# A change to a kernel

A Trainium2 kernel in raw Bass. Each change is traced through the code before it is run; then its result is given, and at the end why.

## The inputs

From the reference program:

~~~python
kernel_name = 'mk_flamingo_gated_d2_seqx_r4_b9a48d'
~~~

The reference program's inputs, by name, type and shape:

~~~text
x: float32 [16, 112, 256]
ctx_1024: float32 [16, 375, 256]
g_xattn: float32 [2]
g_ffn: float32 [2]
L0_xattn_Wq: float32 [16, 256, 16]
L0_xattn_bq: float32 [16, 16]
L0_xattn_Wk: float32 [16, 256, 16]
L0_xattn_bk: float32 [16, 16]
L0_xattn_Wv: float32 [16, 256, 16]
L0_xattn_bv: float32 [16, 16]
L0_xattn_Wo: float32 [256, 256]
L0_xattn_bo: float32 [256]
L0_ffn_router_w: float32 [256, 14]
L0_ffn_rms_w: float32 [14, 256]
L0_ffn_w1: float32 [14, 256, 512]
L0_ffn_w2: float32 [14, 512, 256]
L0_ffn_rms_w_s: float32 [2, 256]
L0_ffn_w1_s: float32 [2, 256, 512]
L0_ffn_w2_s: float32 [2, 512, 256]
L1_xattn_Wq: float32 [256, 256]
L1_xattn_bq: float32 [256]
L1_xattn_Wk: float32 [256, 256]
L1_xattn_bk: float32 [256]
L1_xattn_Wv: float32 [256, 256]
L1_xattn_bv: float32 [256]
L1_xattn_Wo: float32 [256, 256]
L1_xattn_bo: float32 [256]
L1_ffn_router_w: float32 [4, 256]
L1_ffn_rn_g: float32 [256]
L1_ffn_rn_b: float32 [256]
L1_ffn_w1: float32 [4, 256, 512]
L1_ffn_ln_g: float32 [4, 512]
L1_ffn_ln_b: float32 [4, 512]
L1_ffn_w2: float32 [4, 512, 256]
L1_ffn_on_g: float32 [256]
L1_ffn_on_b: float32 [256]
~~~

## The kernel

This version passes the check below. Parts that the changes do not touch are left out, as marked.

~~~python
from contextlib import ExitStack
import concourse.bass as bass
from concourse import mybir
ALU = mybir.AluOpType
ACT = mybir.ActivationFunctionType
AX = mybir.AxisListType.X
F32 = mybir.dt.float32
BF16 = mybir.dt.bfloat16
U32 = mybir.dt.uint32
P = 128
B, T, D = 16, 112, 256
S, SC, C = 375, 3, 125
KD = D // P
# ... lines 14 to 18 left out
HID = 512
HM = HID // P
E0, E0S, E1 = 14, 2, 4
# ... lines 22 to 24 left out
L0_GATE_EPS, L1_GATE_EPS = 1e-9, 1e-8
NBLK = (2 * N - E0 - (2 * N - E0) % P) // P + E0
# ... lines 27 to 30 left out
def three_products(nc, out, left, right, first=True, last=True):
    steps = []
    for (lh, ll), (rh, rl) in zip(left, right):
        steps += [(lh, rh), (ll, rh), (lh, rl)]
    for i, (l, r) in enumerate(steps):
        ins = nc.tensor.matmul(out, l, r, start=first and i == 0, stop=last and i == len(steps) - 1)
    return ins
class Core:
    def __init__(self, nc, ctx):
        self.nc, self.ctx = nc, ctx
# ... lines 41 to 43 left out
        self.xT = [self.sb(f"xT_{p}", [P, KD, N], BF16) for p in ("hi", "lo")]
# ... lines 45 to 49 left out
        self.tg_f = self.sb("tg_f", [P, 2], F32)
        self.mv = self.sb("mv", [T, B, 2], F32)
        self.rstd = self.sb("rstd", [T, B], F32)
        self.gate = self.sb("gate", [T, 2, B], F32)
        self.pos = self.sb("pos", [T, 2, B], mybir.dt.int32)
        self.rstd2 = self.sb("rstd2", [T, B], F32)
        self.ps = ctx.enter_context(nc.psum_tensor("ps", [P, 8, 512], F32))
    def sb(self, name, shape, dt, ctx=None):
        return (ctx or self.ctx).enter_context(self.nc.sbuf_tensor(name, shape, dt))
    def sem(self, name):
        self.sems.append(self.nc.alloc_semaphore(name=name))
        return self.sems[-1]
# ... lines 62 to 71 left out
        def _(sp):
            sp.dma_start(k.xs[:], x.rearrange("b t d -> t b d")).then_inc(x_in, 16)
            sp.dma_start(k.g_x[:], g_xattn.partition_broadcast(P)).then_inc(g_in, 16)
            sp.dma_start(k.g_f[:], g_ffn.partition_broadcast(P)).then_inc(g_in, 16)
            sp.wait_ge(x_in, 16)
        @block.gpsimd
        def _(pool):
            nc.gpsimd.memset(k.ident[:], 0.0).then_inc(id_zero, 1)
            pool.wait_ge(id_zero, 1)
            nc.gpsimd.affine_select(out=k.ident[:], in_=k.ident[:], compare_op=ALU.not_equal, fill=1.0,
                                    base=0, pattern=[[-1, P]], channel_multiplier=1).then_inc(id_done, 1)
            pool.wait_ge(id_done, 1)
        @block.scalar
        def _(act):
            act.wait_ge(g_in, 32)
            nc.scalar.activation(k.tg_x[:], k.g_x[:], ACT.Tanh).then_inc(tanh_done, 1)
            nc.scalar.activation(k.tg_f[:], k.g_f[:], ACT.Tanh).then_inc(tanh_done, 1)
            act.wait_ge(tanh_done, 2)
# ... lines 90 to 162 left out
            def _(pe):
                for g in range(NG):
                    pe.wait_ge(xn_done, (B if rms else 0) + GB * (g + 1))
                    if g >= 2:
                        pe.wait_ge(lo_done, g - 1)
                    bank = 2 * (g % 2)
                    for i in range(GB):
                        for t in range(KD):
                            last = nc.tensor.transpose(k.ps[:, bank + t, i * T:(i + 1) * T],
                                                       k.xn[:, GB * g + i, t * P:(t + 1) * P], k.ident[:T, :T])
                    last.then_inc(full, 1)
def load_square(nc, k, name, weights, scales, ctx):
    n = len(weights)
    parts = [[k.sb(f"{name}_w{i}_{p}", [P, KD, D], BF16, ctx) for p in ("hi", "lo")] for i in range(n)]
    staging = ExitStack()
    raw = k.sb(f"{name}_raw", [P, n, KD, D], F32, staging)
    w_in = [k.sem(f"{name}_in{i}") for i in range(n)]
# ... lines 180 to 182 left out
        def _(sp):
            for i, w in enumerate(weights):
                sp.dma_start(raw[:, i], w.rearrange("(t p) n -> p t n", p=P)).then_inc(w_in[i], 16)
        @block.vector
        def _(dve):
            turned = 0
            for i in range(n):
                dve.wait_ge(w_in[i], 16)
                if scales[i] is not None:
                    nc.vector.tensor_scalar(raw[:, i], raw[:, i], scales[i], None, ALU.mult).then_inc(scaled, 1)
                    turned += 1
                    dve.wait_ge(scaled, turned)
                nc.vector.tensor_copy(parts[i][0][:], raw[:, i]).then_inc(hi_done, 1)
                dve.wait_ge(hi_done, i + 1)
                nc.vector.tensor_tensor(parts[i][1][:], raw[:, i], parts[i][0][:], ALU.subtract).then_inc(lo_done, 1)
            dve.wait_ge(lo_done, n)
# ... lines 199 to 201 left out
    def __init__(self, b, half, odd):
        self.b, self.half, self.odd = b, half, odd
def turn(b):
    return Turn(b, b // 2, b % 2)
class Ring(Turn):
    def __init__(self, quarter, slot):
        super().__init__(4 * quarter + slot, 2 * quarter + slot // 2, slot % 2)
        self.quarter, self.slot = quarter, slot
def ring(b):
    return Ring(b // 4, b % 4)
def l0_attention(nc, k, ctxT, Wq, bq, Wk, bk, Wv, bv, Wo, bo, xd):
    with ExitStack() as ctx:
        sb = lambda name, shape, dt: k.sb("a0_" + name, shape, dt, ctx)
        sem = lambda name: k.sem("a0_" + name)
# ... lines 216 to 218 left out
        pair = sb("pair", [P, 2], F32)
# ... lines 220 to 229 left out
            def _(sp):
                for i, v in enumerate((bq, bk, bv)):
                    sp.dma_start(bias[:, i, :], v).then_inc(b_in, 16)
                sp.dma_start(bo_b[:], bo.partition_broadcast(T)).then_inc(bo_in, 16)
                for g in range(NG):
                    rows = slice(GB * g, GB * (g + 1))
                    sp.wait_ge(q_lo, (g + 1) * KD * 2)
                    for jj in range(JJ):
                        for a, part in ((0, 0), (1, 0), (2, 1)):
                            sp.dma_start(stkQ[32 * a:32 * a + 32, rows, :, jj, :],
                                         QS[32 * jj:32 * jj + 32, part, rows].rearrange("p b t h q -> p b t (h q)")).then_inc(q_in, 16)
                sp.wait_ge(q_in, NG * 3 * JJ * 16)
# ... lines 242 to 263 left out
            def _(pe):
                for g in range(NG):
                    for m in range(KD):
                        n = KD * g + m
                        if n >= 2:
                            pe.wait_ge(q_copied, n - 1)
                        three_products(nc, k.ps[:, n % 2, :GT],
                                       [(wq[0][:, t, m * P:(m + 1) * P], wq[1][:, t, m * P:(m + 1) * P]) for t in range(KD)],
                                       [(k.xT[0][:, t, g * GT:(g + 1) * GT], k.xT[1][:, t, g * GT:(g + 1) * GT])
                                        for t in range(KD)]).then_inc(q_full, 1)
            @block.scalar
            def _(act):
                act.wait_ge(b_in, 48)
                for g in range(NG):
                    for m in range(KD):
                        n = KD * g + m
                        act.wait_ge(q_full, n + 1)
                        nc.scalar.activation(qf[:, m, g * GT:(g + 1) * GT], k.ps[:, n % 2, :GT], ACT.Identity,
                                             bias=bias[:, 0, m:m + 1]).then_inc(q_copied, 1)
                act.wait_ge(q_copied, KD * NG)
# ... lines 284 to 312 left out
        k_sp, k_pool = ([sem(f"kin{q}{i}") for i in range(4)] for q in ("sp", "pool"))
# ... lines 314 to 335 left out
        with nc.Block() as block:
            @block.sync
            def _(sp):
# ... lines 339 to 355 left out
                def emit(p, b, n, w, x, l):
# ... lines 357 to 370 left out
            def _(pe):
# ... lines 372 to 432 left out
                def emit(p, b, n, w, x, l):
                    for s in range(NJ):
                        row, g = (p, 2 + s // 2) if s < 4 else (b, s // 2 - 2)
# ... lines 436 to 451 left out
                        row, g = (p, 3) if s == 1 else (b, s // 2 - 1)
# ... lines 453 to 456 left out
            def _(act):
                act.wait_ge(v_ones, 1)
                def emit(p, b, n, w, x, l):
                    for s in range(NJ):
                        row, g = (p, 2 + s // 2) if s < 4 else (b, s // 2 - 2)
# ... lines 462 to 491 left out
            def _(pool):
# ... lines 493 to 496 left out
                def emit(p, b, n, w, x, l):
# ... lines 498 to 509 left out
            def _(dve):
# ... lines 511 to 530 left out
                def emit(p, b, n, w, x, l):
                    for s in range(NJ):
                        row, g = (p, 2 + s // 2) if s < 4 else (b, s // 2 - 2)
# ... lines 534 to 548 left out
def output_projection(nc, k, name, attn, bv, wo, bo_b, ctx):
    aT = [k.sb(f"{name}_aT_{p}", [P, 2, KD, GT], BF16, ctx) for p in ("hi", "lo")]
    t_full, hi_done, lo_done, y_full, y_used, sum_done = (
        k.sem(f"{name}_o_{s}") for s in ("tfull", "hi", "lo", "yfull", "yused", "sum"))
    with nc.Block() as block:
# ... lines 554 to 577 left out
        def _(act):
            for g in range(NG):
                act.wait_ge(t_full, g + 1)
                if g >= 2:
                    act.wait_ge(y_full, GB * (g - 1))
                for t in range(KD):
                    nc.scalar.activation(aT[0][:, g % 2, t, :], k.ps[:, 2 * (g % 2) + t, :GT], ACT.Identity,
                                         bias=bv[:, t:t + 1]).then_inc(hi_done, 1)
        @block.vector
        def _(dve):
            def low(g):
# ... lines 589 to 604 left out
def linker(engine, sem):
    count = [0]
    def link(ins):
        count[0] += 1
        ins.then_inc(sem, 1)
        engine.wait_ge(sem, count[0])
    return link
# ... lines 612 to 620 left out
def route(nc, k, name, router_dram, E, gate, eps, factor, ctx, rms=None, affine=None):
    EP = max(E, 8)
    sb = lambda n_, shape, dt: k.sb(f"{name}_r_{n_}", shape, dt, ctx)
    sem = lambda n_: k.sem(f"{name}_r_{n_}")
    rt = sb("rt", [P, KD, 2 * E], F32)
    rp = [sb(f"rt{p}", [P, KD, E], BF16) for p in ("hi", "lo")]
    raw = sb("raw", [P, KD, E], F32)
    iota_i, iota = sb("iotai", [T, EP], mybir.dt.int32), sb("iota", [T, EP], F32)
    L = sb("L", [T, B, EP], F32)
    red, m8, idx, idxf = sb("red", [T, B], F32), sb("m8", [T, B, 8], F32), sb("idx", [T, B, 8], U32), sb("idxf", [T, B, 2], F32)
    pick = sb("pick", [T, 2, B, EP], F32)
    ones = sb("ones", [P, T], F32)
    sums = sb("sums", [T, 2 * E], F32)
    r_in, iota_done, parts_done, sums_full, full, exp_ready, exp_done, step = (
        sem(s) for s in ("in", "iota", "parts", "sumsfull", "full", "expready", "exp", "step"))
    over = lambda ap: ap.unsqueeze(2).broadcast_to([T, B, EP])
    logits = k.ps[:T, 0, 0:B * E].rearrange("p (b e) -> p b e", e=E)
    with nc.Block() as block:
        @block.sync
        def _(sp):
            sp.dma_start(raw[:], router_dram).then_inc(r_in, 16)
        @block.gpsimd
        def _(pool):
            nc.gpsimd.iota(iota_i[:], pattern=[[1, EP]], base=0, channel_multiplier=0).then_inc(iota_done, 1)
        @block.tensor
        def _(pe):
            pe.wait_ge(parts_done, 1)
            if affine:
                for t in range(KD):
                    last = nc.tensor.matmul(k.ps[:T, 1, 0:2 * E], ones[:], rt[:, t, :], start=t == 0, stop=t == KD - 1)
                last.then_inc(sums_full, 1)
            for b in range(B):
                last = three_products(nc, logits[:, b, :],
                                      [(k.xT[0][:, t, b * T:(b + 1) * T], k.xT[1][:, t, b * T:(b + 1) * T]) for t in range(KD)],
                                      [(rp[0][:, t, :], rp[1][:, t, :]) for t in range(KD)])
            last.then_inc(full, 1)
        @block.scalar
        def _(act):
            act.wait_ge(exp_ready, 1)
            nc.scalar.activation(L[:], L[:], ACT.Exp).then_inc(exp_done, 1)
        @block.vector
        def _(dve):
            link = linker(dve, step)
            tt, ts = nc.vector.tensor_tensor, nc.vector.tensor_scalar
# ... lines 665 to 667 left out
            if affine:
                scale, offset, rstd = affine
# ... lines 670 to 681 left out
            over_e = lambda ap: ap.unsqueeze(2).broadcast_to([T, B, E])
# ... lines 683 to 715 left out
class Load:
    def __init__(self, n, shared, e, slot):
        self.n, self.shared, self.e, self.slot = n, shared, e, slot
        self.scale = E0 + e if shared else e
# ... lines 720 to 723 left out
class Unit0:
    def __init__(self, u):
        self.u, self.odd = u, u % 2
        self.shared = u // SH if u < 2 * SH else None
        self.block = u - 2 * SH if self.shared is None else None
        self.part = u % SH if self.shared is not None else None
        self.width = P if self.shared is None else QW
SH = B // 2
UNITS = 2 * SH + NBLK
def l0_experts(nc, k, a, xd, yd, filled):
    with ExitStack() as ctx:
        sb = lambda name, shape, dt: k.sb("f0_" + name, shape, dt, ctx)
        sem = lambda name: k.sem("f0_" + name)
        E = E0
        w1 = [sb(f"w1{p}", [P, E0 + 1, KD, HID], BF16) for p in ("hi", "lo")]
        w2 = [sb(f"w2{p}", [P, E0 + 1, HM, D], BF16) for p in ("hi", "lo")]
        NRAW = 2
        raw1 = sb("raw1", [P, NRAW, KD, HID], F32)
        raw2 = sb("raw2", [P, NRAW, HM, D], F32)
        rw = sb("rw", [P, E0 + E0S, KD], F32)
        xg = sb("xg", [P, 3, D], F32)
        xgT = [sb(f"xgT{p}", [P, 2, KD, P], BF16) for p in ("hi", "lo")]
# ... lines 746 to 752 left out
        rt = sb("rt", [P, KD, E], F32)
        rp = [sb(f"rt{p}", [P, KD, E], BF16) for p in ("hi", "lo")]
# ... lines 755 to 758 left out
        L, EX, tmp = (xg[:T, i, 0:B * E].rearrange("p (b e) -> p b e", e=E) for i in range(3))
        pick = sb("pick", [T, 2, B, E], F32)
        Mb = sb("Mb", [T, B + 1, E], BF16)
        top, gate = sb("top", [T, 2, B], F32), k.gate
        red, red2 = sb("red", [T, B], F32), sb("red2", [T, B], F32)
        cnt, nblk, incl, base = (sb(n_, [T, E], F32) for n_ in ("cnt", "nblk", "incl", "base"))
        cmp = yo[:T].rearrange("p i d -> p (i d)")
        ones_e = sb("ones", [T, E], F32)
# ... lines 767 to 769 left out
        units = [Unit0(u) for u in range(UNITS)]
# ... lines 771 to 784 left out
        logits = k.ps[:T, 6, 0:B * E].rearrange("p (b e) -> p b e", e=E)
        rank = k.ps[:T, 7, 0:(B + 1) * E].rearrange("p (b e) -> p b e", e=E)
        over_e = lambda ap: ap.unsqueeze(2).broadcast_to([T, B, E])
# ... lines 788 to 797 left out
        with nc.Block() as block:
# ... lines 799 to 999 left out
            def _(dve):
                link = linker(dve, step)
                tt, ts, stt = nc.vector.tensor_tensor, nc.vector.tensor_scalar, nc.vector.scalar_tensor_tensor
# ... lines 1003 to 1051 left out
                def choose():
# ... lines 1053 to 1117 left out
                for s in range(-2, UNITS):
# ... lines 1119 to 1129 left out
                    if 0 <= s < SH - 2:
                        for l in LOADS[3 + 2 * s:5 + 2 * s]:
# ... lines 1132 to 1138 stand in the diff
        NP = B // 2
        SCALE = D ** -0.5
# ... lines 1141 to 1146 left out
        A = [sb(f"A{p}", [P, KD, D], BF16) for p in ("hi", "lo")]
        V = [sb(f"V{p}", [P, KD, D], BF16) for p in ("hi", "lo")]
        W = [sb(f"W{p}", [P, KD, D + 1], BF16) for p in ("hi", "lo")]
# ... lines 1150 to 1161 left out
        cTp = [sb(f"cT{p}", [P, CP, KD, S], BF16) for p in ("hi", "lo")]
        cR = sb("cR", [C, CR, SC, D], F32)
        qkT = [sb(f"qkT{p}", [P, 2, KD, 2 * T], BF16) for p in ("hi", "lo")]
        pr = sb("pr", [T, 2, S], F32)
        low, den, shift, qbk, rden = (sb(n, [T, B], F32) for n in ("low", "den", "shift", "qbk", "rden"))
# ... lines 1167 to 1172 stand in the diff
        cT_in = [sem(f"ctin{i}") for i in range(CT)]
        cR_in = [sem(f"crin{i}") for i in range(CR)]
        (wide_set, prod_full, split_hi, split_lo, small_set, half_set,
         s_full, m_full, qk_full, y2_full, pt_full, y1_full, x_full, x3_full,
         exp_done, mt_hi, qk_hi, pt_copied, xn_done, xn3_done, xt_hi, xt3_hi, ctx_hi, qbk_done,
         low_done, shift_done, mt_lo, y2_used, qk_lo, add_done, st_done, var_done, v_ready, nm_done, xt_lo, xt3_lo,
         rden_done, y1_used, st3_done, var3_done, v3_ready, nm3_done,
         rstd_done, cb_done, ctx_lo, rstd3_done, r2_ready, r2_step, r2_done) = (
            sem(s) for s in (
                "wideset", "prodfull", "splithi", "splitlo", "smallset", "halfset",
                "sfull", "mfull", "qkfull", "y2full", "ptfull", "y1full", "xfull", "x3full",
                "expdone", "mthi", "qkhi", "ptcopied", "xndone", "xn3done", "xthi", "xt3hi", "ctxhi", "qbkdone",
# ... lines 1185 to 1191 stand in the diff
        two = lambda p: slice(2 * p, 2 * p + 2)
        in_pair = lambda b: slice((b % 2) * T, (b % 2 + 1) * T)
        ps_pair = lambda bank: k.ps[:, bank, 0:KD * 2 * T].rearrange("p (t q) -> p t q", t=KD)
        with nc.Block() as block:
            @block.sync
            def _(sp):
                for i, n in enumerate(("Wq", "Wk")):
                    sp.dma_start(raw[:, i], a["L1_" + n].rearrange("(t p) n -> p t n", p=P)).then_inc(w_in, 16)
                def load(b):
                    if b >= CT:
                        sp.wait_ge(ctx_lo, b - CT + 1)
                    sp.dma_start(cT[:, b % CT], a["ctxT"][b].rearrange("(t p) s -> p t s", p=P)).then_inc(cT_in[b % CT], 16)
                    if b >= CR:
                        sp.wait_ge(m_full, b - CR + 1)
# ... lines 1206 to 1211 stand in the diff
                    for i in range(2):
                        nc.gpsimd.indirect_dma_start(
                            out=yg[:, i, b, :], out_offset=None, in_=yd,
# ... lines 1215 to 1219 left out
                for i in range(FIRST, LAST):
                    if batch(i + 7):
                        gather(i + 7)
                    if i % 2 == 0 and pair((i + 4) // 2):
# ... lines 1224 to 1226 left out
                    if i % 2 == 0 and pair((i - 2) // 2):
# ... lines 1228 to 1231 left out
                    if batch(b):
                        if b == 0:
                            pool.wait_ge(small_set, 4)
                        pool.wait_ge(xn_done, b + 1)
                        nc.gpsimd.tensor_tensor(k.xs[:, b, :], k.xs[:, b, :], cb[:], ALU.add).then_inc(cb_done, 1)
# ... lines 1237 to 1242 stand in the diff
            @block.tensor
            def _(pe):
                pe.wait_ge(b_in, 48)
                pe.wait_ge(wide_set, 2)
                pe.wait_ge(w_in, 32)
# ... lines 1248 to 1300 left out
                def direct(b):
# ... lines 1302 to 1305 left out
                    row = slice(b * T, (b + 1) * T)
# ... lines 1307 to 1316 left out
                def attended(b):
# ... lines 1318 to 1321 left out
                    three_products(nc, k.ps[:T, Y1, :D], [(mT[0][:, b % 2, t, :], mT[1][:, b % 2, t, :]) for t in range(KD)],
                                   [(V[0][:, t, :], V[1][:, t, :]) for t in range(KD)]).then_inc(y1_full, 1)
                def turn_x(p, bank, ready, free, full):
                    pe.wait_ge(ready, 2 * p + 2)
                    at_least(pe, free, p)
                    for t in range(KD):
                        for b in (2 * p, 2 * p + 1):
# ... lines 1329 to 1334 stand in the diff
                    if batch(i - 1):
                        mixed(i - 1)
                    if i % 2 == 1 and pair((i + 1) // 2):
# ... lines 1338 to 1343 left out
                        attended(i - 1)
# ... lines 1345 to 1351 stand in the diff
                    act.dma_start(bias[:, i, :], a["L1_" + v]).then_inc(b_in, 16)
                for i, n in enumerate(("Wv", "Wo")):
                    act.dma_start(raw[:, 2 + i], a["L1_" + n].rearrange("(t p) n -> p t n", p=P)).then_inc(wv_in, 16)
                act.dma_start(bo_b[:], a["L1_bo"].partition_broadcast(T)).then_inc(bo_in, 16)
# ... lines 1356 to 1359 left out
                def x_high(p, bank, full, done):
                    act.wait_ge(full, p + 1)
                    nc.scalar.activation(k.xT[0][:, :, cols(p)], ps_pair(bank), ACT.Copy).then_inc(done, 1)
# ... lines 1363 to 1377 left out
                for i in range(FIRST, LAST):
# ... lines 1379 to 1403 left out
                    if batch(i):
# ... lines 1405 to 1407 left out
                        nc.scalar.activation(pT[:, b % 2], k.ps[:C, PT, 0:SC * T].rearrange("p (c q) -> p c q", c=SC),
                                             ACT.Copy).then_inc(pt_copied, 1)
                    if i % 2 == 1 and pair((i + 3) // 2):
                        for b in (i + 3, i + 4):
                            normed(b, k.rstd, nm2, nm_done, xn_done)
                    if i % 2 == 1 and pair((i - 3) // 2):
                        for b in (i - 3, i - 2):
                            normed(b, rstd3, nm3, nm3_done, xn3_done)
                    if i % 2 == 0 and pair((i + 2) // 2):
                        x_high((i + 2) // 2, X2, x_full, xt_hi)
                    if i % 2 == 0 and pair((i - 4) // 2):
# ... lines 1419 to 1424 stand in the diff
                dve.wait_ge(b_in, 48)
                nc.vector.tensor_copy(wide[:, 0], bias[:, 0, :].unsqueeze(2).broadcast_to([P, KD, T])).then_inc(wide_set, 1)
                nc.vector.tensor_copy(wide[:, 1], bias[:, 2, :].unsqueeze(2).broadcast_to([P, KD, T])).then_inc(wide_set, 1)
                def weights():
                    dve.wait_ge(prod_full, 1)
                    ts(wcol[:], k.ps[:, MT, KD:2 * KD], -SCALE, None, ALU.mult).then_inc(small_set, 1)
                    ts(bqk[:], k.ps[:, MT, 0:KD], -SCALE, None, ALU.mult).then_inc(small_set, 1)
                    ts(c0[:], k.ps[:T, MT, 2 * KD:2 * KD + 1], -SCALE, None, ALU.mult).then_inc(small_set, 1)
                    dve.wait_ge(split_hi, 1)
                    stt(A[1][:], k.ps[:, ST, :].rearrange("p (t n) -> p t n", t=KD), -SCALE, A[0][:],
                        ALU.mult, ALU.subtract).then_inc(split_lo, 1)
                    dve.wait_ge(split_hi, 2)
                    stt(V[1][:], k.ps[:, PT, :].rearrange("p (t n) -> p t n", t=KD), k.tg_x[:, 1:2], V[0][:],
                        ALU.mult, ALU.subtract).then_inc(split_lo, 1)
# ... lines 1439 to 1446 left out
                def front(b):
                    dve.wait_ge(yg_in[b], 32)
                    stt(k.xs[:, b, :], yg[:, 0, b, :], k.gate[:, 0, b:b + 1], k.xs[:, b, :], ALU.mult, ALU.add).then_inc(add_done, 1)
                    dve.wait_ge(add_done, 2 * b + 1)
                    stt(k.xs[:, b, :], yg[:, 1, b, :], k.gate[:, 1, b:b + 1], k.xs[:, b, :], ALU.mult, ALU.add).then_inc(add_done, 1)
# ... lines 1452 to 1455 left out
                    if b % 2 == 1:
                        p = b // 2
                        dve.wait_ge(var_done, b + 1)
                        ts(v2[:, two(p)], k.mv[:, two(p), 1], LN_EPS, None, ALU.add).then_inc(v_ready, 1)
# ... lines 1460 to 1465 stand in the diff
                        dve.wait_ge(s_full, b + 1)
# ... lines 1467 to 1478 stand in the diff
                            dve.wait_ge(qk_hi, KD * (p + 1))
                            stt(qkT[1][:, p % 2, m, :], k.ps[:, QK, m * 2 * T:(m + 1) * 2 * T], bqk[:, m:m + 1], qkT[0][:, p % 2, m, :],
                                ALU.add, ALU.subtract).then_inc(qk_lo, 1)
                    if i % 2 == 1 and pair((i + 3) // 2):
                        p = (i + 3) // 2
                        dve.wait_ge(rstd_done, p + 1)
                        stt(nm2[:, two(p)], k.mv[:, two(p), 0], -1.0, k.rstd[:, two(p)], ALU.mult, ALU.mult).then_inc(nm_done, 1)
                    if i % 2 == 1 and pair((i - 3) // 2):
                        p = (i - 3) // 2
                        dve.wait_ge(rstd3_done, p + 1)
                        stt(nm3[:, two(p)], mv3[:, two(p), 0], -1.0, rstd3[:, two(p)], ALU.mult, ALU.mult).then_inc(nm3_done, 1)
# ... lines 1490 to 1498 left out
                    if batch(i - 1):
                        b = i - 1
                        nc.vector.reciprocal(rden[:, b:b + 1], den[:, b:b + 1]).then_inc(rden_done, 1)
                        dve.wait_ge(y1_full, b + 1)
                        dve.wait_ge(rden_done, b + 1)
                        stt(k.xs[:, b, :], k.ps[:T, Y1, :D], rden[:, b:b + 1], k.xs[:, b, :], ALU.mult, ALU.add).then_inc(y1_used, 1)
# ... lines 1505 to 1508 left out
                        if b % 2 == 1:
                            p = b // 2
                            dve.wait_ge(var3_done, b + 1)
                            ts(v3[:, two(p)], mv3[:, two(p), 1], LN_EPS, None, ALU.add).then_inc(v3_ready, 1)
                    if i % 2 == 0 and pair((i + 2) // 2):
# ... lines 1514 to 1576 stand in the diff
        z = sb("z", [T, 2, HID], F32)
        rf = sb("rf", [P, 2, HM, T], F32)
        rh, rl = sb("rh", [P, 2, HM, T], BF16), sb("rl", [P, 2, HM, T], BF16)
        (eps_set, up_full, st_done, var_done, std_done, rstd_done, shift_done, z_done, t_full, relu_done, r_hi, r_lo,
         y_full, y_used) = (sem(s) for s in ("epsset", "upfull", "st", "var", "std", "rstd", "shift", "z", "tfull",
                                             "relu", "rhi", "rlo", "yfull", "yused"))
        passed = sem("passed")
# ... lines 1584 to 1594 stand in the diff
                    at = lambda r: Unit(e, Turn(2 * (i + h) + r, i + h + r // 2, r % 2))
                    emit(at(0), at(-1), at(-2))
                    emit(at(1), at(0), at(-1))
            emit(None, Unit(E1 - 1, turn(B - 1)), Unit(E1 - 1, turn(B - 2)))
            emit(None, None, Unit(E1 - 1, turn(B - 1)))
        with nc.Block() as block:
            @block.tensor
            def _(pe):
                def emit(s, t, m):
                    if s is not None:
                        at_least(pe, z_done, s.n - 1)
                        three_products(nc, k.ps[:T, s.odd, :],
                                       [(k.xT[0][:, i, bass.ds(s.b * T, T)], k.xT[1][:, i, bass.ds(s.b * T, T)]) for i in range(KD)],
                                       [(w1[0][:, s.e, i, :], w1[1][:, s.e, i, :]) for i in range(KD)]).then_inc(up_full, 1)
                    if t is not None:
                        pe.wait_ge(z_done, t.n + 1)
                        at_least(pe, relu_done, HM * (t.n - 1))
                        for i in range(HM):
# ... lines 1613 to 1615 left out
                    if m is not None:
                        pe.wait_ge(r_lo, m.n + 1)
                        pe.wait_ge(y_used, m.n)
# ... lines 1619 to 1625 stand in the diff
                def emit(s, t, m):
                    if s is not None:
                        act.wait_ge(var_done, s.n + 1)
                        at_least(act, rstd_done, s.n - 1)
                        nc.scalar.activation(std[:, s.odd:s.odd + 1], mv[:, s.odd, 1:2], ACT.Sqrt, bias=eps[:, 0:1]).then_inc(std_done, 1)
                    if t is not None:
                        act.wait_ge(t_full, t.n + 1)
                        at_least(act, r_lo, t.n - 1)
                        for i in range(HM):
                            nc.scalar.activation(rf[:, t.odd, i, :], k.ps[:, 2 + t.odd, i * T:(i + 1) * T], ACT.Relu,
                                                 bias=ln[:, 1, t.e, i:i + 1], scale=ln[:, 0, t.e, i:i + 1]).then_inc(relu_done, 1)
                    if s is not None:
                        act.wait_ge(shift_done, s.n + 1)
# ... lines 1639 to 1645 stand in the diff
                    if t is not None:
# ... lines 1647 to 1657 stand in the diff
                        dve.wait_ge(up_full, s.n + 1)
                        nc.vector.bn_stats(stats[:, s.odd, :], k.ps[:T, s.odd, :]).then_inc(st_done, 1)
# ... lines 1660 to 1665 left out
                        nc.vector.reciprocal(rstd[:, s.odd:s.odd + 1], std[:, s.odd:s.odd + 1]).then_inc(rstd_done, 1)
                        dve.wait_ge(rstd_done, s.n + 1)
                        nc.vector.scalar_tensor_tensor(shift[:, s.odd:s.odd + 1], mv[:, s.odd, 0:1], -1.0, rstd[:, s.odd:s.odd + 1],
                                                       ALU.mult, ALU.mult).then_inc(shift_done, 1)
                    if t is not None:
                        dve.wait_ge(relu_done, HM * t.n + HM)
                        at_least(dve, y_full, t.n - 1)
                        nc.vector.tensor_copy(rh[:, t.odd], rf[:, t.odd]).then_inc(r_hi, 1)
                    if m is not None:
                        dve.wait_ge(y_full, m.n + 1)
                        y, o, g = k.ps[:T, 4 + m.odd, :D], acc[:, bass.ds(m.b, 1), :].rearrange("p o d -> p (o d)"), gate[:, bass.ds(m.b, 1), m.e]
                        if m.e == 0:
                            nc.vector.tensor_scalar(o, y, g, None, ALU.mult).then_inc(y_used, 1)
# ... lines 1679 to 1685 stand in the diff
        with nc.Block() as block:
            @block.vector
            def _(dve):
# ... lines 1689 to 1694 left out
                nc.vector.reciprocal(k.rstd[:], s_all[:]).then_inc(r_done, 1)
# ... lines 1696 to 1709 left out
            def _(act):
                act.wait_ge(v_done, B)
                nc.scalar.activation(s_all[:], k.mv[:, :, 1], ACT.Sqrt, bias=eps[:, 0:1]).then_inc(sq_done, 1)
            @block.sync
            def _(sp):
                for g in range(NG):
                    sp.wait_ge(x_done, g + 1)
                    sp.dma_start(a["out"][GB * g:GB * (g + 1)].rearrange("b t d -> t b d"),
                                 k.xs[:, GB * g:GB * (g + 1), :]).then_inc(stored, 16)
                sp.wait_ge(stored, 16 * NG)
# ... lines 1720 to 1723 left out
        def _(sp):
            sp.dma_start(out.rearrange("b t d -> t b d"), k.xs[:]).then_inc(stored, 16)
            sp.wait_ge(stored, 16)
def build(nc, a, out, stages=4):
    a = dict(a, out=out)
    with ExitStack() as ctx:
        k = Core(nc, ctx)
# ... lines 1731 to 1733 left out
        yd = nc.dram_tensor("f0_yd", (NBLK * P, D), F32, kind="Internal").ap()
        l0_attention(nc, k, a["ctxT"], a["L0_Wq"], a["L0_bq"], a["L0_Wk"], a["L0_bk"], a["L0_Wv"], a["L0_bv"],
                     a["L0_Wo"], a["L0_bo"], xd)
        k.release()
        if stages >= 2:
# ... lines 1739 to 1748 stand in the diff
    import numpy as np
    import concourse.bacc as bacc
# ... lines 1751 to 1755 left out
    a = {"x": of["x"], "ctx": of["ctx_1024"], "ctxT": np.transpose(of["ctx_1024"], (0, 2, 1)),
# ... lines 1757 to 1785 left out
~~~

## The check

Each version is built for the chip and then run in the instruction-level simulator with its race detector on. The run must end, and the outputs must be finite and agree with the reference within bounds. A version can fail by a data race, a semaphore race, a deadlock, NaN or inf, wrong values, a read of memory that it has not written, or a refusal by the build. The simulator fills memory that was never written with NaN and refuses most reads of bytes that still belong to an earlier tile.

## Change 1, to the kernel above

~~~diff
--- before.py
+++ after.py
@@ -1132,7 +1132,16 @@
                             split1(l)
                     if s == SH - 2:
                         split1(LOADS[-1])
-def l1_attention(nc, k, a, yd):
+class Ready:
+    def __init__(self, nc, k, ctx):
+        sb = lambda name, shape, dt: k.sb("f1_" + name, shape, dt, ctx)
+        self.w1 = [sb(f"w1{p}", [P, E1, KD, HID], BF16) for p in ("hi", "lo")]
+        self.w2 = [sb(f"w2{p}", [P, E1, HM, D], BF16) for p in ("hi", "lo")]
+        self.ln = sb("ln", [P, 2, E1, HM], F32)
+        self.on = sb("on", [T, 2, D], F32)
+        self.offset = sb("offset", [T, E1], F32)
+        self.logits = sb("logits", [T, B, E1], F32)
+def l1_attention(nc, k, a, yd, f1):
     with ExitStack() as ctx:
         sb = lambda name, shape, dt: k.sb("a1_" + name, shape, dt, ctx)
         sem = lambda name: k.sem("a1_" + name)
@@ -1167,6 +1176,19 @@
         pT = sb("pT", [C, 2, SC, T], F32)
         mT = [sb(f"mT{p}", [P, 2, KD, T], BF16) for p in ("hi", "lo")]
         X2, QK, ST, PT, MT, Y1, Y2, X3 = range(8)
+        raw1 = sb("raw1", [P, E1, KD, HID], F32)
+        raw2 = sb("raw2", [P, E1, HM, D], F32)
+        rn = sb("rn", [P, 2, KD], F32)
+        rw = sb("rw", [P, KD, E1], F32)
+        rt = sb("rt", [P, 2, KD, E1], F32)
+        rp = [sb(f"rt{p}", [P, KD, E1], BF16) for p in ("hi", "lo")]
+        ones = sb("ones", [P, T], F32)
+        LOG = KD * 2 * T
+        logits = k.ps[:T, X3, LOG:LOG + B * E1].rearrange("p (b e) -> p b e", e=E1)
+        e_in = [sem(f"ein{e}") for e in range(E1)]
+        r_in, vec_in, rt_done, rp_done, off_full, off_done, w_hi, w_lo, log_full, log_done, on_done = (
+            sem(s) for s in ("rin", "vecin", "rtdone", "rpdone", "offfull", "offdone", "whi", "wlo", "logfull", "logdone", "ondone"))
+        SPLIT_FROM, LOW_FROM = 4, 6
         w_in, b_in, bo_in = sem("win"), sem("bin"), sem("boin")
         wv_in = sem("wvin")
         yg_in = [sem(f"ygin{b}") for b in range(B)]
@@ -1185,7 +1207,7 @@
                 "lowdone", "shiftdone", "mtlo", "y2used", "qklo", "adddone", "stdone", "vardone", "vready", "nmdone", "xtlo", "xt3lo",
                 "rdendone", "y1used", "st3done", "var3done", "v3ready", "nm3done",
                 "rstddone", "cbdone", "ctxlo", "rstd3done", "r2ready", "r2step", "r2done"))
-        FIRST, LAST = -6, B + 5
+        FIRST, LAST = -6, B + 6
         batch = lambda b: 0 <= b < B
         pair = lambda p: 0 <= p < NP
         cols = lambda p: slice(2 * p * T, 2 * (p + 1) * T)
@@ -1206,6 +1228,19 @@
                     sp.dma_start(cR[:, b % CR], a["ctx"][b].rearrange("(c p) d -> p c d", p=C)).then_inc(cR_in[b % CR], 16)
                 for b in range(B):
                     load(b)
+                    if b == 2:
+                        sp.dma_start(rw[:], a["F1_router_w"].rearrange("(t p) e -> p t e", p=P)).then_inc(r_in, 16)
+                        for i, n in enumerate(("rn_g", "rn_b")):
+                            sp.dma_start(rn[:, i, :], a["F1_" + n]).then_inc(r_in, 16)
+                        for i, n in enumerate(("ln_g", "ln_b")):
+                            sp.dma_start(f1.ln[:, i], a["F1_" + n]).then_inc(vec_in, 16)
+                        for i, n in enumerate(("on_g", "on_b")):
+                            sp.dma_start(f1.on[:, i, :], a["F1_" + n].partition_broadcast(T)).then_inc(vec_in, 16)
+                    if 3 <= b < 3 + E1:
+                        e = b - 3
+                        sp.dma_start(raw1[:, e], a["F1_w1"][e].rearrange("(t p) n -> p t n", p=P)).then_inc(e_in[e], 16)
+                        sp.dma_start(raw2[:, e], a["F1_w2"][e].rearrange("(t p) n -> p t n", p=P)).then_inc(e_in[e], 16)
+                sp.wait_ge(vec_in, 64)
             @block.gpsimd
             def _(pool):
                 def gather(b):
@@ -1237,6 +1272,14 @@
                         pool.wait_ge(ctx_hi, b + 1)
                         at_least(pool, s_full, b - CP + 1)
                         nc.gpsimd.tensor_tensor(cTp[1][:, b % CP], cT[:, b % CT], cTp[0][:, b % CP], ALU.subtract).then_inc(ctx_lo, 1)
+                    n = i - LOW_FROM
+                    if 0 <= n < 2 * E1:
+                        pool.wait_ge(w_hi, n + 1)
+                        if n % 2 == 0:
+                            nc.gpsimd.tensor_tensor(f1.w1[1][:, n // 2], raw1[:, n // 2], f1.w1[0][:, n // 2], ALU.subtract).then_inc(w_lo, 1)
+                        else:
+                            nc.gpsimd.tensor_tensor(f1.w2[1][:, n // 2], raw2[:, n // 2], f1.w2[0][:, n // 2], ALU.subtract).then_inc(w_lo, 1)
+                pool.wait_ge(w_lo, 2 * E1)
                 pool.wait_ge(r2_ready, 1)
                 nc.gpsimd.tensor_tensor(k.rstd2[:], v3[:], half[:, 0:1].broadcast_to([T, B]), ALU.pow).then_inc(r2_done, 1)
                 pool.wait_ge(r2_done, 1)
@@ -1329,6 +1372,18 @@
                             last = nc.tensor.transpose(k.ps[:, bank, t * 2 * T + (b % 2) * T:t * 2 * T + (b % 2 + 1) * T],
                                                        k.xn[:, b, t * P:(t + 1) * P], k.ident[:T, :T])
                     last.then_inc(full, 1)
+                def routed(p):
+                    pe.wait_ge(xt3_lo, p + 1)
+                    if p == 0:
+                        pe.wait_ge(rp_done, 2)
+                        for t in range(KD):
+                            last = nc.tensor.matmul(k.ps[:T, X3, 0:E1], ones[:], rt[:, 1, t, :], start=t == 0, stop=t == KD - 1)
+                        last.then_inc(off_full, 1)
+                    for b in (2 * p, 2 * p + 1):
+                        row = slice(b * T, (b + 1) * T)
+                        last = three_products(nc, logits[:, b, :], [(k.xT[0][:, t, row], k.xT[1][:, t, row]) for t in range(KD)],
+                                              [(rp[0][:, t, :], rp[1][:, t, :]) for t in range(KD)])
+                    last.then_inc(log_full, 1)
                 for i in range(FIRST, LAST):
                     if batch(i):
                         scores(i)
@@ -1345,7 +1400,11 @@
                     if i % 2 == 0 and pair((i + 2) // 2):
                         turn_x((i + 2) // 2, X2, xn_done, xt_lo, x_full)
                     if i % 2 == 0 and pair((i - 4) // 2):
+                        if i == 6:
+                            pe.wait_ge(off_done, 1)
                         turn_x((i - 4) // 2, X3, xn3_done, xt3_lo, x3_full)
+                    if i % 2 == 1 and pair((i - 5) // 2):
+                        routed((i - 5) // 2)
             @block.scalar
             def _(act):
                 for i, v in enumerate(("bq", "bk", "bv")):
@@ -1419,6 +1478,13 @@
                         x_high((i - 4) // 2, X3, x3_full, xt3_hi)
                     if batch(i + 2) and i >= 0:
                         ctx_high(i + 2)
+                    n = i - SPLIT_FROM
+                    if 0 <= n < 2 * E1:
+                        act.wait_ge(e_in[n // 2], 32)
+                        if n % 2 == 0:
+                            nc.scalar.activation(f1.w1[0][:, n // 2], raw1[:, n // 2], ACT.Copy).then_inc(w_hi, 1)
+                        else:
+                            nc.scalar.activation(f1.w2[0][:, n // 2], raw2[:, n // 2], ACT.Copy).then_inc(w_hi, 1)
             @block.vector
             def _(dve):
                 tt, ts, stt = nc.vector.tensor_tensor, nc.vector.tensor_scalar, nc.vector.scalar_tensor_tensor
@@ -1460,6 +1526,16 @@
                 def x_low(p, bank, high, done):
                     dve.wait_ge(high, p + 1)
                     tt(k.xT[1][:, :, cols(p)], ps_pair(bank), k.xT[0][:, :, cols(p)], ALU.subtract).then_inc(done, 1)
+                def router():
+                    nc.vector.memset(ones[:], 1.0).then_inc(rt_done, 1)
+                    dve.wait_ge(r_in, 48)
+                    for j in range(2):
+                        for t in range(KD):
+                            ts(rt[:, j, t, :], rw[:, t, :], rn[:, j, t:t + 1], None, ALU.mult).then_inc(rt_done, 1)
+                    dve.wait_ge(rt_done, 1 + 2 * KD)
+                    nc.vector.tensor_copy(rp[0][:], rt[:, 0]).then_inc(rp_done, 1)
+                    dve.wait_ge(rp_done, 1)
+                    tt(rp[1][:], rt[:, 0], rp[0][:], ALU.subtract).then_inc(rp_done, 1)
                 for i in range(FIRST, LAST):
                     if batch(i):
                         b = i
@@ -1467,12 +1543,16 @@
                         nc.vector.tensor_reduce(low[:, b:b + 1], k.ps[:T, ST, :S], AX, ALU.min).then_inc(low_done, 1)
                         dve.wait_ge(low_done, b + 1)
                         dve.wait_ge(qbk_done, b + 1)
-                        stt(shift[:, b:b + 1], low[:, b:b + 1], qbk[:, b:b + 1], qbk[:, b:b + 1], ALU.add, ALU.subtract).then_inc(shift_done, 1)
+                        ts(shift[:, b:b + 1], low[:, b:b + 1], qbk[:, b:b + 1], qbk[:, b:b + 1], ALU.add, ALU.subtract).then_inc(shift_done, 1)
                     if batch(i - 1):
                         b = i - 1
                         dve.wait_ge(mt_hi, b + 1)
                         tt(mT[1][:, b % 2], k.ps[:, MT, 0:KD * T].rearrange("p (t q) -> p t q", t=KD), mT[0][:, b % 2],
                            ALU.subtract).then_inc(mt_lo, 1)
+                    if i == 6:
+                        dve.wait_ge(off_full, 1)
+                        dve.wait_ge(log_full, 1)
+                        nc.vector.tensor_copy(f1.offset[:], k.ps[:T, X3, 0:E1]).then_inc(off_done, 1)
                     if i % 2 == 1 and pair((i + 1) // 2):
                         p = (i + 1) // 2
                         for m in range(KD):
@@ -1514,63 +1594,32 @@
                         x_low((i + 2) // 2, X2, xt_hi, xt_lo)
                     if i % 2 == 0 and pair((i - 4) // 2):
                         x_low((i - 4) // 2, X3, xt3_hi, xt3_lo)
+                    if i == 2:
+                        router()
+                    if i == 8:
+                        dve.wait_ge(vec_in, 64)
+                        ts(f1.on[:], f1.on[:], k.tg_f[:T, 1:2], None, ALU.mult).then_inc(on_done, 1)
                 tt(low[:], mv3[:, :, 1], rstd3[:], ALU.mult).then_inc(r2_step, 1)
                 dve.wait_ge(r2_step, 1)
                 tt(low[:], low[:], rstd3[:], ALU.mult).then_inc(r2_step, 1)
                 dve.wait_ge(r2_step, 2)
                 dve.wait_ge(rstd3_done, NP)
                 ts(v3[:], low[:], LN_EPS, None, ALU.add).then_inc(r2_ready, 1)
-def l1_experts(nc, k, a):
+                dve.wait_ge(log_full, NP)
+                nc.vector.tensor_copy(f1.logits[:], logits).then_inc(log_done, 1)
+                dve.wait_ge(log_done, 1)
+def l1_experts(nc, k, a, f1):
     with ExitStack() as ctx:
         sb = lambda name, shape, dt: k.sb("f1_" + name, shape, dt, ctx)
         sem = lambda name: k.sem("f1_" + name)
         gate = sb("gate", [T, B, E1], F32)
-        rn = sb("rn", [P, 2, KD], F32)
-        ln = sb("ln", [P, 2, E1, HM], F32)
-        on = sb("on", [T, 2, D], F32)
-        raw1 = sb("raw1", [P, 2, KD, HID], F32)
-        raw2 = sb("raw2", [P, 2, HM, D], F32)
-        w1 = [sb(f"w1{p}", [P, E1, KD, HID], BF16) for p in ("hi", "lo")]
-        w2 = [sb(f"w2{p}", [P, E1, HM, D], BF16) for p in ("hi", "lo")]
-        w_in = [sem("win0"), sem("win1")]
-        rn_in, vec_in, on_done, w1_hi, w1_lo, w2_hi, w2_lo = (
-            sem(s) for s in ("rnin", "vecin", "on", "w1hi", "w1lo", "w2hi", "w2lo"))
-        with nc.Block() as block:
-            @block.sync
-            def _(sp):
-                for i, n in enumerate(("rn_g", "rn_b")):
-                    sp.dma_start(rn[:, i, :], a["F1_" + n]).then_inc(rn_in, 16)
-                for i, n in enumerate(("ln_g", "ln_b")):
-                    sp.dma_start(ln[:, i], a["F1_" + n]).then_inc(vec_in, 16)
-                for i, n in enumerate(("on_g", "on_b")):
-                    sp.dma_start(on[:, i, :], a["F1_" + n].partition_broadcast(T)).then_inc(vec_in, 16)
-                for e in range(E1):
-                    if e >= 2:
-                        sp.wait_ge(w1_lo, e - 1)
-                        sp.wait_ge(w2_lo, e - 1)
-                    sp.dma_start(raw1[:, e % 2], a["F1_w1"][e].rearrange("(t p) n -> p t n", p=P)).then_inc(w_in[e % 2], 16)
-                    sp.dma_start(raw2[:, e % 2], a["F1_w2"][e].rearrange("(t p) n -> p t n", p=P)).then_inc(w_in[e % 2], 16)
-            @block.scalar
-            def _(act):
-                for e in range(E1):
-                    act.wait_ge(w_in[e % 2], 32 * (e // 2 + 1))
-                    nc.scalar.activation(w1[0][:, e], raw1[:, e % 2], ACT.Copy).then_inc(w1_hi, 1)
-                    nc.scalar.activation(w2[0][:, e], raw2[:, e % 2], ACT.Copy).then_inc(w2_hi, 1)
-            @block.vector
-            def _(dve):
-                for e in range(E1):
-                    dve.wait_ge(w1_hi, e + 1)
-                    nc.vector.tensor_tensor(w1[1][:, e], raw1[:, e % 2], w1[0][:, e], ALU.subtract).then_inc(w1_lo, 1)
-                    dve.wait_ge(w2_hi, e + 1)
-                    nc.vector.tensor_tensor(w2[1][:, e], raw2[:, e % 2], w2[0][:, e], ALU.subtract).then_inc(w2_lo, 1)
-                dve.wait_ge(vec_in, 64)
-                nc.vector.tensor_scalar(on[:], on[:], k.tg_f[:T, 1:2], None, ALU.mult).then_inc(on_done, 1)
-                dve.wait_ge(on_done, 1)
-                dve.wait_ge(w2_lo, E1)
-                dve.wait_ge(rn_in, 32)
-        with ExitStack() as rctx:
-            route(nc, k, "f1", a["F1_router_w"].rearrange("(t p) e -> p t e", p=P), E1, gate, L1_GATE_EPS,
-                  1.0, rctx, affine=(rn[:, 0, :], rn[:, 1, :], k.rstd2[:]))
+        w1, w2, ln, on = f1.w1, f1.w2, f1.ln, f1.on
+        L, EX, tmp, first, second = (sb(n, [T, B, E1], F32) for n in ("L", "EX", "tmp", "first", "second"))
+        order = sb("order", [T, E1], F32)
+        red, total = sb("red", [T, B], F32), sb("total", [T, B], F32)
+        order_set, step, exp_ready, exp_done = sem("orderset"), sem("step"), sem("expready"), sem("exp")
+        over_e = lambda ap: ap.unsqueeze(2).broadcast_to([T, B, E1])
+        over_b = lambda ap: ap.unsqueeze(1).broadcast_to([T, B, E1])
         acc = sb("acc", [T, B, D], F32)
         stats, mv = sb("stats", [T, 2, 6], F32), sb("mv", [T, 2, 2], F32)
         std, rstd, shift, eps = (sb(n, [T, 2], F32) for n in ("std", "rstd", "shift", "eps"))
@@ -1584,11 +1633,13 @@
         class Unit:
             def __init__(self, e, r):
                 self.e, self.r, self.b, self.odd, self.n = e, r, r.b, r.odd, e * B + r.b
-        def units(eng, emit):
+        def units(eng, emit, choose):
             for e in range(E1):
                 PEEL = 2 if e else 4
                 before = lambda r: Unit(e, turn(r)) if r >= 0 else Unit(e - 1, turn(B + r)) if e else None
                 for r in range(PEEL):
+                    if e == 0 and r == 2:
+                        choose()
                     emit(Unit(e, turn(r)), before(r - 1), before(r - 2))
                 h = PEEL // 2
                 with eng.Fori(0, (B - PEEL) // 2) as i:
@@ -1619,7 +1670,7 @@
                         three_products(nc, k.ps[:T, 4 + m.odd, :D],
                                        [(rh[:, m.odd, i, :], rl[:, m.odd, i, :]) for i in range(HM)],
                                        [(w2[0][:, m.e, i, :], w2[1][:, m.e, i, :]) for i in range(HM)]).then_inc(y_full, 1)
-                units(pe, emit)
+                units(pe, emit, lambda: None)
             @block.scalar
             def _(act):
                 act.wait_ge(eps_set, 1)
@@ -1639,7 +1690,10 @@
                         at_least(act, t_full, s.n - 1)
                         nc.scalar.activation(z[:, s.odd, :], k.ps[:T, s.odd, :], ACT.Identity, bias=shift[:, s.odd:s.odd + 1],
                                              scale=rstd[:, s.odd:s.odd + 1]).then_inc(z_done, 1)
-                units(act, emit)
+                def choose():
+                    act.wait_ge(exp_ready, 1)
+                    nc.scalar.activation(EX[:], L[:], ACT.Exp).then_inc(exp_done, 1)
+                units(act, emit, choose)
             @block.gpsimd
             def _(pool):
                 def emit(s, t, m):
@@ -1647,11 +1701,13 @@
                         pool.wait_ge(r_hi, t.n + 1)
                         at_least(pool, y_full, t.n - 1)
                         nc.gpsimd.tensor_tensor(rl[:, t.odd], rf[:, t.odd], rh[:, t.odd], ALU.subtract).then_inc(r_lo, 1)
-                units(pool, emit)
+                units(pool, emit, lambda: None)
             @block.vector
             def _(dve):
                 dve.sem_inc(y_used, 1)
                 nc.vector.memset(eps[:], LN_EPS).then_inc(eps_set, 1)
+                for e in range(E1):
+                    nc.vector.memset(order[:, e:e + 1], float(E1 - e)).then_inc(order_set, 1)
                 dve.wait_ge(eps_set, 1)
                 def emit(s, t, m):
                     if s is not None:
@@ -1679,7 +1735,34 @@
                         else:
                             dve.wait_ge(y_used, m.n - B + 2)
                             nc.vector.scalar_tensor_tensor(o, y, g, o, ALU.mult, ALU.add).then_inc(y_used, 1)
-                units(dve, emit)
+                def choose():
+                    link = linker(dve, step)
+                    tt, ts, stt = nc.vector.tensor_tensor, nc.vector.tensor_scalar, nc.vector.scalar_tensor_tensor
+                    link(tt(L[:], f1.logits[:], over_e(k.rstd2[:]), ALU.mult))
+                    link(tt(L[:], L[:], over_b(f1.offset[:]), ALU.add))
+                    link(nc.vector.reduce_max(red[:], L[:], AX))
+                    tt(L[:], L[:], over_e(red[:]), ALU.subtract).then_inc(exp_ready, 1)
+                    dve.wait_ge(exp_ready, 1)
+                    dve.wait_ge(order_set, E1)
+                    link(ts(first[:], L[:], 0.0, None, ALU.is_equal))
+                    link(tt(tmp[:], first[:], over_b(order[:]), ALU.mult))
+                    link(nc.vector.reduce_max(red[:], tmp[:], AX))
+                    link(tt(first[:], tmp[:], over_e(red[:]), ALU.is_equal))
+                    dve.wait_ge(exp_done, 1)
+                    link(stt(L[:], first[:], -1e30, L[:], ALU.mult, ALU.add))
+                    link(nc.vector.reduce_max(red[:], L[:], AX))
+                    link(tt(second[:], L[:], over_e(red[:]), ALU.is_equal))
+                    link(tt(tmp[:], second[:], over_b(order[:]), ALU.mult))
+                    link(nc.vector.reduce_max(red[:], tmp[:], AX))
+                    link(tt(second[:], tmp[:], over_e(red[:]), ALU.is_equal))
+                    link(tt(first[:], first[:], second[:], ALU.add))
+                    link(tt(first[:], first[:], EX[:], ALU.mult))
+                    link(nc.vector.reduce_sum(red[:], first[:], AX))
+                    link(nc.vector.reduce_sum(total[:], EX[:], AX))
+                    link(stt(red[:], total[:], L1_GATE_EPS, red[:], ALU.mult, ALU.add))
+                    link(nc.vector.reciprocal(red[:], red[:]))
+                    link(tt(gate[:], first[:], over_e(red[:]), ALU.mult))
+                units(dve, emit, choose)
         s_all, stats_all = sb("sall", [T, B], F32), sb("statsall", [T, B, 6], F32)
         a_done, v_done, sq_done, r_done, n_done, g_done, add_done, x_done, stored = (
             sem(s) for s in ("ostat", "ovar", "osq", "or", "on1", "on2", "on3", "ox", "stored"))
@@ -1739,10 +1822,11 @@
             l0_experts(nc, k, a, xd, yd, k.filled)
             k.release()
         if stages >= 3:
-            l1_attention(nc, k, a, yd)
+            f1 = Ready(nc, k, ctx)
+            l1_attention(nc, k, a, yd, f1)
             k.release()
         if stages >= 4:
-            l1_experts(nc, k, a)
+            l1_experts(nc, k, a, f1)
         else:
             store(nc, k, out)
 def kernel(**inputs):
~~~

### Trace

1. The hunks in order.
   - `Ready`: persistent SBUF tiles `w1`, `w2`, `ln`, `on`, `offset`, `logits` under the `f1_` prefix.
   - `l1_attention` set-up: `raw1`, `raw2`, `rn`, `rw`, `rt`, `rp`, `ones`; PSUM view `logits` in bank X3 (7); `e_in` (4) and eleven more semaphores.
   - `LAST` goes from B+5 to B+6.
   - Sync: router, vector and expert loads placed between the context loads.
   - GpSimd: low halves of the weights, n = i-6.
   - PE: `routed(p)`, plus a wait on `off_done` at i = 6.
   - ACT: high halves, n = i-4.
   - DVE: `router()`, `shift` by `ts` in place of `stt`, the offset copy at i = 6, `on` scaling at i = 8, the final logits copy.
   - `l1_experts`: the load block and `route` are removed; `choose` is put into `units` for ACT and DVE; `order` memsets are added.
   - `build`: `f1` is created in the outer `ctx`.

2. PSUM columns of bank 7. `ps_pair` covers KD*2*T = 2*2*112 = 448 fp32 columns. `LOG` = 448 and B*E1 = 64, so logits occupy 448..511, ending exactly at the 2 KiB bank. Offsets use columns 0..3, inside the transpose area, so they must be copied out before the next transposes.

3. Does a `start` in bank 7 destroy earlier logits? Every `three_products` group starts and finishes before the next begins on PE, and transposes write only columns 0..447. The Trainium skill's PSUM page states that a first matmul clears written-bits over the bank, not data. No group is left open across another's start: within `routed`, the offset pair (t = 0, 1) closes before b = 0 begins. Finished logits keep their values.

4. Trips of bank 7. At i = 4, PE runs `turn_x(0, X3, ...)`; ACT's `x_high(0)` then DVE's `x_low(0)` follow, giving `xt3_lo` = 1. At i = 5, `routed(0)` waits `xt3_lo` >= 1 and `rp_done` >= 2, writes offsets (`off_full` 1), then logits for b = 0, 1 (`log_full` 1). At i = 6, DVE waits `off_full` 1 and `log_full` 1, and copies columns 0..3. Could PE be writing bank 7 meanwhile? Its next write there is `turn_x(1)`, behind `pe.wait_ge(off_done, 1)`. ACT's `x_high(1)` needs `x3_full` 2, later still. That bank conflict closes on the `off_done` wait.

5. Middle trip p = 4: `turn_x` at i = 12, `routed(4)` at i = 13 behind `xt3_lo` >= 5; `turn_x(5)` at i = 14 is later in PE order, and the readers of pair 5 wait on `x3_full` 6. MATMULs start and complete in program order, so that count also covers `routed(4)`. Last trip: `routed(7)` at i = 19, `log_full` = 8 = NP. DVE's final copy waits for `log_full` NP, with no PE writer left.

6. Can the i = 6 waits form a cycle? DVE's copy needs only PE's i = 5 work. That needs DVE's i = 4 `x_low(0)` and i = 2 `router()`, both earlier on DVE. PE's `off_done` wait is met by DVE early in i = 6, after waits on `s_full` 7 and `mt_hi` 6; PE's scores(6) and mixed(5) are issued ahead of the i = 6 `turn_x`. No cycle is seen.

7. `router()`: one memset and four scalings make `rt_done` 5 = 1 + 2*KD, which is waited before `rp[0]`; `rp_done` 1 is waited before `rp[1]`, which makes 2. PE's wait at 2 therefore covers `ones`, `rt` and both `rp`. `r_in` gets 16 from `rw` and 32 from `rn`, waited at the full 48. Each `e_in[e]` gets two DMAs, waited at 32; `vec_in` gets four, waited at 64 by both sync and DVE. No partial DMA count is used.

8. Weight split. ACT n = 0 (i = 4) waits `e_in[0]`, issued after `load(3)`; n = 6 (i = 10) waits `e_in[3]`, issued after `load(6)`. `load(6)` needs at most `m_full` 6 or `ctx_lo` 6, from earlier iterations. GpSimd n = 0 at i = 6 waits `w_hi` 1, n = 7 at i = 13 waits `w_hi` 8, then `w_lo` >= 8 at the end. All operands are in SBUF. `raw1` and `raw2` have one slot for each expert, so no load overwrites a slot still being read. Closed.

9. Does `ts` change `shift`? Before: (`low` + `qbk`) - `qbk`, the last as a tensor. After: the same two operations with `qbk` as both pointer scalars. The Trainium skill's VectorE page requires two [P, 1] scalars to share a dtype; both are F32. `low_done` and `qbk_done` are waited first. The value and the fp32 rounding order match.

10. `on_done` is never waited. Is the scaled `on` safe for the next block? DVE later waits on `log_done`, raised by a later instruction of its own strict-FIFO queue, whose writes follow the i = 8 scaling by many instructions. `off_done` is waited by PE. `ln` is covered by sync's `vec_in` wait.

11. `LAST` = 22 adds i = 21. Printed guards there: batch(20) false; pair((21-5)//2) = pair(8) false; pair(9) and pair(12) false. The printed code does nothing extra.

12. Router value. `rt[:, 0]` is w*g and `rt[:, 1]` is w*b. The transposed xn3 is already mean-free, so logits*rstd2 + offset is the affine norm's router output. `rstd2` is written by GpSimd before its `r2_done` wait. The old route also summed the scale columns; any use of them would be in left-out lines, but with a mean of about zero they could contribute nothing material.

13. `choose` on DVE. L is scaled, offset and shifted by its maximum; `exp_ready` 1. ACT writes EX from L; DVE waits `exp_done` before overwriting L, closing that write-after-read. `order` is 4, 3, 2, 1 with `order_set` 4 waited. Ties pick the lowest index, since unmatched entries of `tmp` are 0 and `red` is at least 1. The -1e30 mask is finite. Gate = EX/(top sum + eps*total), which equals p/(top sum of p + eps) for p = EX/total. Each link waits its own step.

14. Placement. `choose` runs at e = 0, r = 2, before the first `m` (turn 0) reads `gate`. Before that, DVE's emit(1) waits `relu_done` 4, which ACT's emit(1) supplies once t_full is met; ACT's later z needs `shift_done` 2, which DVE issues ahead of that wait. ACT reaches `exp_ready` after emit(1) and DVE raises it without needing ACT's emit(2). No cycle.

15. Names and space. `Ready`'s names (`f1_w1hi`, `f1_offset`, `f1_logits` and so on) do not meet the printed ones of `l1_experts`. Persistent growth is about 34 KiB and attention growth about 33 KiB per partition. The tiles that attention uses are large (`xs`, `xn`, and `yg` if it holds all 16 batches), but the allocations of these, CT, CP, CR and several tiles are left out, so the total cannot be formed. This stays a residual build risk.

16. Weighing. No printed line gives a race, hang or wrong value. The riskiest new access is the offset copy from bank 7 between transposes, closed by `log_full` >= 1 on DVE and `off_done` on PE. The forecast is a pass, with SBUF space as the main remaining doubt.

Verdict before the run: it passes the check (chance of passing: 80 in 100).

### Result

The version passed the check. It also gave the right result on a Trainium2 chip.

## Why change 1 passed

A near version failed with a data race:

~~~text
PsumBankConflict: PSUM bank conflict (core 0): DVE READ(ps) and the earlier PE WRITE(ps) both use PSUM bank 7, partitions 0-31, and nothing orders them: the earlier instruction is PE instruction #4921 and engine DVE is only synchronized with PE instructions through #4909.
Prior Instruction I-14584 :  PE Matmult out=[dt.float32@ps_set+4036:[[4096, 112], [1, 4]]] in=[dt.bfloat16@a1_rtlo_set+4:[[8, 128], [1, 4]], dt.bfloat16@xT_hi_set+1904:[[3584, 128], [1, 112]]] start_tensor_calc=False stop_tensor_calc=True tile_size=(128, 128) tile_position=(0, 0)  update:S[a1_logfull]++1
[cut]
~~~

From that version to this one:

~~~diff
--- before.py
+++ after.py
@@ -1550,4 +1550,8 @@
                         tt(mT[1][:, b % 2], k.ps[:, MT, 0:KD * T].rearrange("p (t q) -> p t q", t=KD), mT[0][:, b % 2],
                            ALU.subtract).then_inc(mt_lo, 1)
+                    if i == 6:
+                        dve.wait_ge(off_full, 1)
+                        dve.wait_ge(log_full, 1)
+                        nc.vector.tensor_copy(f1.offset[:], k.ps[:T, X3, 0:E1]).then_inc(off_done, 1)
                     if i % 2 == 1 and pair((i + 1) // 2):
                         p = (i + 1) // 2
@@ -1593,7 +1597,4 @@
                     if i == 2:
                         router()
-                    if i == 5:
-                        dve.wait_ge(off_full, 1)
-                        nc.vector.tensor_copy(f1.offset[:], k.ps[:T, X3, 0:E1]).then_inc(off_done, 1)
                     if i == 8:
                         dve.wait_ge(vec_in, 64)
~~~

The change holds at bank 7 (`X3`), which holds the transposes, the offset columns 0..3 and the logits from column `LOG` = 448. `routed(0)` raises `off_full` after the offset pair, then issues logit products for b = 0 and 1 into the same bank. `dve.wait_ge(log_full, 1)` names the logit products that DVE's offset copy must follow, but at `i == 6` DVE has already waited for `s_full` 7, raised by scores(6), which PE issues after `routed(0)`, so that wait covers them too; `pe.wait_ge(off_done, 1)` then holds `turn_x(1, ...)` back until the copy is done.

The near version copied at `i == 5` behind `off_full` alone. Its message fits exactly. Two batches of 3*KD = 6 matmuls make 12, and #4909 plus 12 is #4921. That instruction carries `S[a1_logfull]++`, and its output offset 4036 is 7*512 + 448 + 4, the logits of b = 1. So #4909 is the last offset matmul, and DVE was ordered only against that.

Disjoint columns do not help. The rule is in the message and in the Trainium skill's PSUM page: two engines must be ordered per bank and 32-partition quadrant, not per address. The move to `i == 6` is a second difference; whether the old place with the added wait would pass is not run.

The trace in hindsight. The forecast was right. Step 4 decided it, with step 16: the copy, already behind `s_full` 7, waits on `log_full` as well as `off_full`, and PE's next write waits on `off_done`. Step 2's 448 + 64 = 512 recounts correctly, as does step 5's `log_full` = 8.



Step 10 rests on DVE's wait on `log_done` for the scaled `on`: `on_done` is never waited, but `log_done` is raised by a later instruction of the same queue, and waiting for it covers the scaling. Step 12 rests on left-out lines for the dropped column sums, and step 15 leaves the space total open. The pass settles space and the router's values for this input. The simulator's pass leaves step 10's ordering on the chip unproven; the one chip run only gave a right result.

To carry over. When an engine copies one part of a PSUM bank while PE goes on to write other columns of that bank, check that the copy waits for PE's last write before it and that PE's next write waits for the copy. A semaphore on the copied columns alone is not enough.
